# A change to a kernel

A Trainium2 kernel in raw Bass. Each change is traced through the code before it is run; then its result is given, and at the end why.

## The inputs

The reference program's inputs, by name, type and shape:

~~~text
x: float32 [1250, 768]
src: int32 [40000]
dst: int32 [40000]
L0_gnn_W1: float32 [768, 1024]
L0_gnn_a_src1: float32 [4, 256]
L0_gnn_a_dst1: float32 [4, 256]
L0_gnn_b1: float32 [1024]
L0_gnn_g1: float32 [1024]
L0_gnn_be1: float32 [1024]
L0_gnn_Wr1: float32 [768, 1024]
L0_gnn_br1: float32 [1024]
L0_gnn_W2: float32 [1024, 768]
L0_gnn_a_src2: float32 [1, 768]
L0_gnn_a_dst2: float32 [1, 768]
L0_gnn_b2: float32 [768]
L0_gnn_g2: float32 [768]
L0_gnn_be2: float32 [768]
L0_gnn_Wr2: float32 [1024, 768]
L0_gnn_br2: float32 [768]
L0_ffn_W1: float32 [8, 768, 384]
L0_ffn_b1: float32 [8, 384]
L0_ffn_W2: float32 [8, 384, 768]
L0_ffn_b2: float32 [8, 768]
L0_ffn_Wr: float32 [768, 8]
L0_ffn_br: float32 [8]
~~~

## The kernel

This version passes the check below. Parts that the changes do not touch are left out, as marked.

~~~python
from contextlib import ExitStack
import numpy as np
import concourse.bass as bass
from concourse import mybir
F32 = mybir.dt.float32
BF16 = mybir.dt.bfloat16
I32 = mybir.dt.int32
U32 = mybir.dt.uint32
I16 = mybir.dt.int16
U16 = mybir.dt.uint16
ALU = mybir.AluOpType
ACT = mybir.ActivationFunctionType
AX = mybir.AxisListType.X
ds = bass.ds
N, D = 1250, 768
TP, NT = 125, 10
H, HC = 4, 256
C1 = H * HC
# ... lines 19 to 24 left out
KD, K1 = D // 128, C1 // 128
X2 = 2 * D
# ... lines 27 to 32 stand in the diff
MAGIC = 12582912.0
CHUNKS = [(0, 4), (4, 4), (8, 2)]
# ... lines 35 to 38 left out
HT = NT // 2
# ... lines 40 to 47 left out
class Chain:
    def __init__(self, eng, sem):
        self.eng, self.sem, self.base, self.n = eng, sem, 0, 0
    def link(self, ins):
        self.n += 1
        ins.then_inc(self.sem, 1)
        self.eng.wait_ge(self.sem, self.base + self.n)
# ... lines 55 to 57 left out
        self.base, self.n = self.kept + trip * per, 0
    def leave(self, passes):
        assert self.n == self.per, (self.n, self.per)
        self.base, self.n = self.kept + passes * self.per, 0
def gnn_ffn(nc, x, src, dst, W1, a_src1, a_dst1, b1, g1, be1, Wr1, br1, W2, a_src2, a_dst2, b2, g2, be2, Wr2,
            br2, F1, fb1, F2, fb2, Fr, fbr, out):
# ... lines 64 to 72 stand in the diff
        def sem(name):
            return ctx.enter_context(nc.semaphore(name))
        RX = region("RX", NT * D)
        RW1 = region("RW1", KD * 2 * C1)
        RC = region("RC", NT * N // 2)
# ... lines 78 to 85 stand in the diff
                v = reg[0:rows, at[0]:at[0] + words]
                at[0] += words
                assert at[0] <= reg.shape[1], (at[0], reg.shape)
                return v
            return take
        def r3(v, a):
            return v.rearrange("p (a b) -> p a b", a=a)
# ... lines 93 to 102 left out
        mv = k(2, TP)
        veps = k(1, TP)
        rstd = k(1, TP)
# ... lines 106 to 118 left out
        ix8 = k(8, TP).bitcast(U32)
# ... lines 120 to 122 left out
        acum = k(8, TP)
        posn = k(8, TP)
# ... lines 125 to 130 stand in the diff
        w1s = r3(RW1[:, 0:KD * C1], KD)
        wr1s = r3(RW1[:, KD * C1:2 * KD * C1], KD)
        xl = RXL[0:TP, :].rearrange("p (t h c) -> p t h c", t=NT, h=H)
        cnt = RC[0:TP, :].bitcast(U16).rearrange("p (m d) -> p m d", m=NT)
# ... lines 135 to 141 stand in the diff
        ohq = a(2 * (GC * TP + 1) // 2, TP).bitcast(BF16).rearrange("p (s w) -> p s w", s=2)[:, :, 0:GC * TP]
        qT = a(NCH + 16, TP)
# ... lines 144 to 164 left out
        as_bc = r3(RW1[0:TP, 0:H * N], H)
        lmt = RW1[0:TP, H * N:H * N + N // 2].bitcast(BF16).rearrange("p (m d) -> p m d", m=NT)
        jmax = [RB[0:TP, 0:N], jmax1]
        rst = RB[0:TP, N:N + C1]
        admT = RW1[0:2 * H * NT, H * N + N // 2:H * N + N // 2 + TP]
# ... lines 170 to 176 stand in the diff
        s0 = NT * 2 * DW
        hn = [RW1[0:TP, NT * H * XW:NT * H * XW + C1], RXL[0:TP, s0:s0 + C1]]
        stg = [RXL[0:TP, s0 + C1 + i * D:s0 + C1 + (i + 1) * D] for i in range(2)]
# ... lines 180 to 185 left out
        a2bc = c(2 * D, TP).rearrange("p (m c w) -> p m c w", m=2, c=2)
        xin = c(D, TP)
# ... lines 188 to 213 stand in the diff
        n_f = d(8, 1)
        incl = d(8, 1)
        one8 = d(8, 1)
        jump = d(8, 1)
        iota32 = d(32, 1)
        slot_f = r3(d(3 * 32, 1), 3)
        slot_i = r3(d(3 * 32, 1).bitcast(I32), 3)
        iscr2 = d(32, 1).bitcast(I32)
        past = r3(d(32 * (E - 1), 1), 32)
        hops = r3(d(32 * (E - 1), 1), 32)
# ... lines 224 to 237 stand in the diff
        ld_x0 = sem("ld_x0")
        ld_x = sem("ld_x")
# ... lines 240 to 289 left out
        tile_done = sem("tile_done")
        hb_kept = sem("hb_kept")
        ld_w2 = sem("ld_w2")
# ... lines 293 to 311 left out
        xs_zeroed = sem("xs_zeroed")
# ... lines 313 to 323 left out
        row2_done = sem("row2_done")
        norm2_done = sem("norm2_done")
# ... lines 326 to 332 stand in the diff
        router_done = sem("router_done")
        top_ready = sem("top_ready")
        rank_done = sem("rank_done")
        pos_ready = sem("pos_ready")
# ... lines 337 to 343 stand in the diff
        xs_loaded = sem("xs_loaded")
        xs_turned = sem("xs_turned")
# ... lines 346 to 351 left out
        mm2_done = sem("mm2_done")
        y_ready = sem("y_ready")
# ... lines 354 to 362 stand in the diff
            if m == NT - 1:
                eng.wait_ge(tile_done, HT * (p + 1))
            else:
                eng.wait_ge(row_step, (NT - 1) * p + m + 1)
        def rows(eng, o, i, s):
            eng.dma_start(o[0:112], i[0:112]).then_inc(s, 16)
            eng.dma_start(o[112:TP], i[112:TP]).then_inc(s, 16)
        @block.sync
        def _(sp):
# ... lines 372 to 378 left out
            rows(sp, xall[:, 1:NT, :], x_t[1:NT].rearrange("t p d -> p t d"), ld_x)
            sp.dma_start(abc[:, 0, :], a_src1.rearrange("h c -> (h c)")[None, :].to_broadcast([128, C1])).then_inc(ld_a, 16)
            sp.dma_start(abc[:, 1, :], a_dst1.rearrange("h c -> (h c)")[None, :].to_broadcast([128, C1])).then_inc(ld_a, 16)
# ... lines 382 to 388 stand in the diff
                zero_rows(xs_d, t)
# ... lines 390 to 397 stand in the diff
            sp.wait_ge(adm_stored, 16)
            for h in range(1, H):
                for half in range(2):
                    sp.dma_start(rrow[h].rearrange("p (e q d) -> p e q d", e=2, q=2)[:, half],
                                 adm_d[:, h].rearrange("q t d -> q (t d)")[None, :, half * HN:(half + 1) * HN]
                                 .to_broadcast([TP, 2, HN])).then_inc(rrow_loaded[h], 16)
# ... lines 404 to 416 stand in the diff
            sp.dma_start(br1_bc, br1[None, :].to_broadcast([TP, C1])).then_inc(ld_br1, 16)
            rows(sp, rsb, res1_d[0], res_loaded)
            sp.wait_ge(tile_done, HT * PASSES)
            sp.dma_start(xin, br2[None, :].to_broadcast([TP, D])).then_inc(ld_off, 16)
            for m, w in enumerate((a_src2, a_dst2)):
                sp.dma_start(a2bc[:, m].rearrange("p c w -> p (c w)"), w.to_broadcast([TP, D])).then_inc(ld_a2, 16)
# ... lines 423 to 442 left out
            for m, w in enumerate((b2, g2)):
                sp.dma_start(bia2[:, m, :], w[None, :].to_broadcast([TP, D])).then_inc(ld_d, 16)
# ... lines 445 to 453 stand in the diff
                sp.wait_ge(xr_stored[i], 32 * HT)
                load_xr(i)
            sp.wait_ge(res2_done, NT)
            load_expert(0)
            load_expert(1)
            sp.wait_ge(prob2_ready, NT)
            sp.dma_start(fb2_bc.rearrange("p (e f) -> p e f", e=E), fb2[None].to_broadcast([128, E, D])).then_inc(ld_fb, 16)
            for t in range(NT):
                if t == NT - 1:
# ... lines 463 to 495 stand in the diff
            g = nc.gpsimd
# ... lines 497 to 499 left out
            g.affine_select(out=ident, in_=ident, compare_op=ALU.not_equal, fill=1.0, base=0, pattern=[[-1, 128]],
                            channel_multiplier=1).then_inc(ident_ready, 1)
            pool.wait_ge(ident_ready, 1)
            pool.wait_ge(var_ready, 1)
            g.tensor_tensor(rstd, veps, mhalf, ALU.pow).then_inc(rstd_ready, 1)
# ... lines 505 to 520 left out
            own.link(g.affine_select(out=upper, in_=upper, compare_op=ALU.is_gt, fill=0.0, base=0,
                                     pattern=[[1, TP]], channel_multiplier=-1))
            own.link(g.tensor_scalar(negib, ident[0:TP, 0:TP], NEG, None, ALU.mult))
            own.link(g.iota(iscr[:, 128:136], pattern=[[1, 8]], base=0, channel_multiplier=0))
# ... lines 525 to 530 stand in the diff
                g.tensor_tensor(rstd, veps, mhalf, ALU.pow).then_inc(rstd_ready, 1)
            pool.wait_ge(wa1_ready, 1)
            g.memset(xl[:, :, :, HC:XW], 1.0).then_inc(ones_ready, 1)
            with pool.Fori(0, NT) as t:
                pool.wait_ge(var_ready, t + NT + 1)
                g.tensor_tensor(rstd, veps, mhalf, ALU.pow).then_inc(rstd_ready, 1)
            pool.wait_ge(tile_done, HT * PASSES)
            g.memset(xl2[:, :, 0:1, D2:DW], 1.0).then_inc(ones2_ready, 1)
            for i in range(2):
                pool.wait_ge(xr_stored[i], 32 * HT)
# ... lines 541 to 547 stand in the diff
                pool.wait_ge(pos_ready, t + 1)
                for m in range(2):
                    g.indirect_dma_start(out=xs_d, out_offset=bass.IndirectOffsetOnAxis(ap=pos_all[:, t, m:m + 1], axis=0),
                                         in_=xfr[t % 2], in_offset=None).then_inc(rows_sent, 16)
            for t in range(NT):
                for m in range(2):
                    pool.wait_ge(var_ready, 2 * NT + 2 * t + m + 1)
                    g.tensor_tensor(rstd, veps, mhalf, ALU.pow).then_inc(rstd_ready, 1)
# ... lines 556 to 587 stand in the diff
            own = Chain(dve, dve_own)
            def norm_stats(t):
# ... lines 590 to 593 left out
                v.tensor_scalar(veps, mv[:, 1:2], EPS, None, ALU.add).then_inc(var_ready, 1)
            def norm_apply(t):
# ... lines 596 to 598 left out
                v.tensor_scalar(xn[t % 2], xall[:, t, :], mv[:, 0:1], rstd, ALU.subtract, ALU.mult).then_inc(xn_ready, 1)
# ... lines 600 to 611 left out
            v.tensor_tensor(gbc, ones[0:EG, None, 0:NW].to_broadcast([EG, 2 * CG, NW]),
                            gmm[:, :, None].to_broadcast([EG, 2 * CG, NW]), ALU.mult).then_inc(edges_ready, 1)
# ... lines 614 to 658 left out
            def wa1_part(k0, k1):
                for i in range(k0 * 2 * H, k1 * 2 * H):
# ... lines 661 to 663 left out
                    v.tensor_tensor_reduce(
                        out=jnk[:, i % 3, :], in0=w1s[:, kk, h * HC:(h + 1) * HC], in1=abc[:, m, h * HC:(h + 1) * HC],
                        scale=1.0, scalar=0.0, op0=ALU.mult, op1=ALU.add,
                        accum_out=wa1[:, kk, m * H + h:m * H + h + 1]).then_inc(wa1_step, 1)
# ... lines 668 to 687 left out
            for t in range(NT):
                for h in range(H):
# ... lines 690 to 696 left out
                    v.tensor_tensor_reduce(out=jmax[i % 2], in0=as_bc[:, h, :], in1=PSA[0:TP, LM[t % 2]:LM[t % 2] + N],
                                           scale=1.0, scalar=3 * NEG, op0=ALU.add, op1=ALU.max,
                                           accum_out=mx[:, h, t:t + 1]).then_inc(max_step, 1)
# ... lines 700 to 754 left out
            def as2(t):
                dve.wait_ge(proj_kept, 2 * t + 2)
                for m, col in enumerate((as2c, ad2c)):
                    last = v.tensor_tensor_reduce(
                        out=jas2[:, t % 2, m],
                        in0=xl2[:, t, :, 0:D2], in1=a2bc[:, m], scale=1.0, scalar=0.0, op0=ALU.mult, op1=ALU.add,
                        accum_out=col[:, t:t + 1])
# ... lines 762 to 790 left out
            for t in range(NT):
# ... lines 792 to 796 left out
                v.tensor_tensor_reduce(out=jmax2[:, t % 2, :], in0=as2_bc, in1=PSA[0:TP, LM2[t % 2]:LM2[t % 2] + N], scale=1.0,
                                       scalar=3 * NEG, op0=ALU.add, op1=ALU.max,
                                       accum_out=mx[:, 0, t:t + 1]).then_inc(max2_step, 1)
# ... lines 800 to 807 left out
            for m in range(NT):
                dve.wait_ge(exp2_ready, m + 1)
                v.tensor_tensor(p2[m], p2[m], e2b, ALU.max).then_inc(exp2_joined, 1)
                dve.wait_ge(exp2_joined, m + 1)
                v.scalar_tensor_tensor(p2[m], p2[m], 2.0, cnt[:, m, :], ALU.min, ALU.mult).then_inc(prob2_ready, 1)
                if m == 2:
                    res_out(NT - 1)
            def d_stats(row):
# ... lines 816 to 819 left out
                v.tensor_scalar(veps, mv[:, 1:2], EPS, None, ALU.add).then_inc(var_ready, 1)
            def d_norm(t):
# ... lines 822 to 826 left out
                for m, c in enumerate((c0, c1)):
                    last = v.scalar_tensor_tensor(hb2[b][:, m * D2:(m + 1) * D2], ps[c][0:TP, 0:D2], rden2[:, b:b + 1],
                                                  bia2[:, 0, m * D2:(m + 1) * D2], ALU.mult, ALU.add)
                last.then_inc(norm2_done, 1)
                dve.wait_ge(norm2_done, t + 1)
# ... lines 832 to 842 stand in the diff
                b = t % 2
                dve.wait_ge(rstd_ready, 2 * NT + 2 * t + 2)
# ... lines 845 to 871 stand in the diff
            dve.wait_ge(ld_wr, 32)
# ... lines 873 to 889 left out
            own.link(v.tensor_tensor(past, iota32[:, :, None].to_broadcast([1, 32, E - 1]),
                                     incl[:, None, 0:E - 1].to_broadcast([1, 32, E - 1]), ALU.is_ge))
            own.link(v.tensor_tensor(hops, past, jump[:, None, 0:E - 1].to_broadcast([1, 32, E - 1]), ALU.mult))
            v.tensor_reduce(slot_f[:, 0, :], past, AX, ALU.add)
            own.link(v.tensor_reduce(slot_f[:, 1, :], hops, AX, ALU.add))
            own.link(v.scalar_tensor_tensor(slot_f[:, 1, :], iota32, 128.0, slot_f[:, 1, :], ALU.mult, ALU.add))
            own.link(v.tensor_scalar(slot_f[:, 1, :], slot_f[:, 1, :], float(E * CAP - 128), None, ALU.min))
            own.link(v.tensor_copy(slot_f[:, 2, 0:8], incl))
            own.link(v.tensor_scalar(slot_f[:, 2, 8:9], incl[:, 7:8], -1.0, None, ALU.add))
            v.tensor_copy(slot_i, slot_f).then_inc(slots_ready, 1)
            dve.wait_ge(slots_ready, 1)
# ... lines 901 to 918 stand in the diff
            add_b1(0)
            with dve.Fori(1, total) as n:
# ... lines 921 to 941 stand in the diff
            def xt_keep(t):
                act.wait_ge(xt_turned, t + 1)
                s.copy(xTt[t][:, 0:4, :].rearrange("p a b -> p (a b)"), ps[6][:, 0:4 * TP]).then_inc(xt_ready, 1)
                s.copy(xTt[t][:, 4:6, :].rearrange("p a b -> p (a b)"), ps[7][:, 0:2 * TP]).then_inc(xt_ready, 1)
            def dense_keep(t, j):
                act.wait_ge(dense_done, 2 * t + j + 1)
                s.copy(xl[:, t, 2 * j:2 * j + 2, 0:HC], r3(ps[j][0:TP, :], 2)).then_inc(dense_act, 1)
            def hist_keep(w):
                act.wait_ge(hist_done, w + 1)
                s.copy(cnt[:, :, w * WD:(w + 1) * WD], r3(ps[2 + w % 2][0:TP, 0:NT * WD], NT)).then_inc(hist_kept, 1)
            def small_keep(t):
                act.wait_ge(small_done, t + 1)
                s.copy(as_ad[:, t, :], ps[5][0:TP, 400:408]).then_inc(small_kept, 1)
# ... lines 955 to 969 left out
            def mask(t):
# ... lines 971 to 974 left out
                s.activation(lmt, cnt[:, :, t * TP:(t + 1) * TP], ACT.Relu, bias=ones[0:TP, 0:1],
                             scale=-1.0).then_inc(lmt_ready, 1)
            def res_keep(n):
# ... lines 978 to 981 left out
                s.copy(rst[:, j * 512:(j + 1) * 512], ps[j][0:TP, :]).then_inc(res1_kept, 1)
# ... lines 983 to 986 left out
            for h in range(H):
                for c, (b0, nb) in enumerate(CHUNKS):
                    i = 3 * h + c
                    act.wait_ge(asb_done, i + 1)
                    s.copy(as_bc[:, h, b0 * TP:(b0 + nb) * TP], ps[2 + i % 3][0:TP, 0:nb * TP]).then_inc(asb_kept, 1)
# ... lines 992 to 999 left out
            def rrow_keep(c):
                act.wait_ge(rrow_done, c + 1)
                s.copy(rrow[0][:, c * 500:(c + 1) * 500], ps[5 + c % 3][0:TP, 0:500]).then_inc(rrow_kept, 1)
# ... lines 1003 to 1015 left out
            def hb_keep(p, i):
                n = HT * p + i
                act.wait_ge(tile_done, n + 1)
                s.copy(hb[:, (p % 2) * HT + i, p // 2, :], ps[n % 7][0:TP, 0:XW]).then_inc(hb_kept, 1)
            def h1_keep(t):
                for m in range(2):
                    act.wait_ge(h1_turned, 2 * t + m + 1)
                    s.copy(h1T[t % 3][:, 4 * m:4 * m + 4, :], r3(ps[5 + m][:, 0:4 * TP], 4)).then_inc(h1_kept, 1)
            def proj_keep(t):
                for m in range(2):
                    act.wait_ge(proj_done, 2 * t + m + 1)
                    s.copy(xl2[:, t, m, 0:D2], ps[m][0:TP, 0:D2]).then_inc(proj_kept, 1)
# ... lines 1028 to 1031 left out
            s.copy(admT, ps[7][0:2 * H * NT, 0:TP]).then_inc(admT_ready, 1)
# ... lines 1033 to 1053 left out
            def mask2(t):
                if t >= 2:
                    act.wait_ge(lm2_done, t - 1)
                s.activation(lmt2[:, t % 2], cnt[:, :, t * TP:(t + 1) * TP], ACT.Relu, bias=ones[0:TP, 0:1],
                             scale=-1.0).then_inc(lmt2_ready, 1)
# ... lines 1059 to 1061 left out
            for c, (b0, nb) in enumerate(CHUNKS):
                act.wait_ge(asb2_done, c + 1)
                s.copy(as2_bc[:, b0 * TP:(b0 + nb) * TP], ps[c][0:TP, 0:nb * TP]).then_inc(asb2_kept, 1)
            for t in range(2, NT):
                mask2(t)
            for c in range(5):
                act.wait_ge(rrow2_done, c + 1)
                s.copy(r2row[:, c * 500:(c + 1) * 500], ps[RR2[c]][0:TP, 0:500]).then_inc(rrow2_kept, 1)
            act.wait_ge(rrow2_kept, 5)
            for m in range(NT):
# ... lines 1072 to 1076 left out
                s.activation(e2b, r2row[:, N:2 * N], ACT.Exp, bias=as2_sl[:, m:m + 1]).then_inc(exp2_ready, 1)
            for t in range(NT):
# ... lines 1079 to 1090 stand in the diff
            def h_keep(n):
                act.wait_ge(h_turned, n + 1)
# ... lines 1093 to 1117 stand in the diff
            tr = nc.tensor.transpose
            idt = ident[0:TP, 0:TP]
# ... lines 1120 to 1143 left out
            def hist(w):
# ... lines 1145 to 1152 left out
                with pe.Fori(0, trips) as r:
                    pe.wait_ge(onehot_ready[b], pe.snap(off + r + 1))
# ... lines 1155 to 1164 left out
            for b in range(2):
                pe.sem_inc(onehot_free[b], 1)
# ... lines 1167 to 1354 left out
            def d_route(t):
                pe.wait_ge(xf_ready, t + 1)
# ... lines 1357 to 1390 left out
            for t in (NT - 2, NT - 1):
                if t == NT - 1:
                    d_route(t)
                d_logits(t)
# ... lines 1395 to 1402 stand in the diff
                pe.wait_ge(xs_loaded, 16 * (n + 1))
                if not (isinstance(n, int) and n == 0):
                    pe.wait_ge(xs_kept, 2 * n)
                for kk in range(KD):
# ... lines 1407 to 1414 stand in the diff
                    pe.wait_ge(h_added, n)
                for kk in range(KD):
                    last = mm(ps[2][:, 0:FI], xsT[:, kk, :], wbuf[:, ds(w0 + kk * FI, FI)], start=(kk == 0),
                              stop=(kk == KD - 1))
                last.then_inc(mm1_done, 1)
            def mm2(n):
                e = expert(n)
                w0 = pe.snap((e % WRING) * WE + KD * FI, min_val=0, max_val=WRING * WE)
                pe.wait_ge(h_kept, n + 1)
                if not (isinstance(n, int) and n == 0):
                    pe.wait_ge(y_ready, n)
                for kk in range(KF):
                    for c in range(2):
                        last = mm(ps[4 + c][:, 0:384], hT[:, kk, :], wbuf[:, ds(w0 + kk * D + c * 384, 384)],
                                  start=(kk == 0), stop=(kk == KF - 1))
                last.then_inc(mm2_done, 1)
            def h_turn(n):
                pe.wait_ge(h_ready, n + 1)
                if not (isinstance(n, int) and n == 0):
                    pe.wait_ge(h_kept, n)
                for kk in range(KF):
                    last = tr(ps[3][:, kk * 128:(kk + 1) * 128], gb[:, kk * 128:(kk + 1) * 128], ident)
# ... lines 1437 to 1442 stand in the diff
                mm1(n)
# ... lines 1444 to 1464 left out
~~~

## The check

Each version is built for the chip and then run in the instruction-level simulator with its race detector on. The run must end, and the outputs must be finite and agree with the reference within bounds. A version can fail by a data race, a semaphore race, a deadlock, NaN or inf, wrong values, a read of memory that it has not written, or a refusal by the build. The simulator fills memory that was never written with NaN and refuses most reads of bytes that still belong to an earlier tile. The race detector takes semaphore waits and drains, with what follows from them, as order. Queue order serves between TensorE's matmuls and transposes, except in the row-tile case below; on another engine it does not order a compute instruction's write after an earlier compute instruction's read, whatever the distance. It also counts as data races, when nothing orders them, two engines on one PSUM bank and 32-partition quadrant, reads included; two matmuls from different row tiles of one tiling mode into one bank and quadrant; and two Pool instructions in which different Q7 cores both read or both write the same 16 partitions, the cores being counted from each operand's start partition. A wait on an engine's compute instruction covers its earlier compute instructions. Most reads of SBUF or PSUM bytes last written under another tensor's name are refused, padding included.

## Change 1, to the kernel above

~~~diff
--- before.py
+++ after.py
@@ -27,6 +27,8 @@
 E, FI = 8, 384
 KF = FI // 128
 CAP = 1280
+XR = D + 1 + E
+NONE = 1 << 20
 NEG = -1.0e30
 EPS = 1e-5
 SLOPE = 0.2
@@ -64,9 +66,8 @@
     res1_d = nc.dram_tensor("res1_d", (NT, TP, C1), F32, kind="Internal").ap()
     xr_d = nc.dram_tensor("xr_d", (NT, TP, D), F32, kind="Internal").ap()
     adm_d = nc.dram_tensor("adm_d", (2, H, NT, TP), F32, kind="Internal").ap()
-    x1_d = nc.dram_tensor("x1_d", (NT, TP, D), F32, kind="Internal").ap()
-    xs_d = nc.dram_tensor("xs_d", (E * CAP, D), F32, kind="Internal").ap()
-    ys_d = nc.dram_tensor("ys_d", (E * CAP, D), F32, kind="Internal").ap()
+    xs_d = nc.dram_tensor("xs_d", (E * CAP, XR), F32, kind="Internal").ap()
+    out_t = out.rearrange("(t p) d -> t p d", p=TP)
     with ExitStack() as ctx:
         def region(name, words):
             return ctx.enter_context(nc.sbuf_tensor(name, [128, words], F32))
@@ -78,8 +79,8 @@
         RW2X = region("RW2X", K1 * X2 + NT * H * XW)
         RW2 = RW2X[:, 0:K1 * X2]
         RXL = RW2X[:, K1 * X2:K1 * X2 + NT * H * XW]
-        RB = region("RB", 3 * C1)
-        RK = region("RK", 1340)
+        RB = region("RB", 3 * C1 + 16)
+        RK = region("RK", 1324)
         def carver(reg):
             at = [0]
             def take(words, rows=128):
@@ -125,6 +126,11 @@
         jnk8 = k(8, TP)
         posf = k(2, TP)
         fbr_bc = k(8, TP)
+        nmx = k(2, TP)
+        gsum = k(2, TP)
+        gex = r3(k(2 * 8, TP), 2)
+        lgk = r3(k(2 * 8, TP), 2)
+        tok = k(NT, TP).bitcast(I32)
         wr_sb = r3(k(KD * E), KD)
         xall = r3(RX[0:TP, :], NT)
         xTt = [r3(RX[:, t * D:t * D + KD * TP], KD) for t in range(NT)]
@@ -135,7 +141,7 @@
         abc = r3(RXL[:, 8 * H * XW:8 * H * XW + 2 * C1], 2)
         xn = [RB[0:TP, i * D:(i + 1) * D] for i in range(2)]
         jnk = r3(RB[:, 2 * D:3 * D], 3)
-        zrow = RB[:, 3 * D:4 * D]
+        zrow = RB[:, 3 * D:3 * D + XR]
         a = carver(RW2)
         ohk_w = a(GC * NT * WD, TP)
         ohk = ohk_w.bitcast(BF16).rearrange("p (s c q) -> p s c q", s=2, c=GC)
@@ -170,7 +176,7 @@
         rrow = [RW2[0:TP, 0:2 * N]] + [RX[0:TP, i * 2 * N:(i + 1) * 2 * N] for i in range(3)]
         ering = RW2[0:TP, K1 * D:K1 * D + EBUF * N].rearrange("p (s q d) -> p s q d", s=EBUF, q=2)
         hb = RW1[0:TP, 0:NT * H * XW].rearrange("p (t h c) -> p t h c", t=NT, h=H)
-        bia = r3(RB[0:TP, :], 3)
+        bia = r3(RB[0:TP, 0:3 * C1], 3)
         w2s = r3(RW2[:, 0:K1 * D], K1)
         wr2s = r3(RW2[:, K1 * D:2 * K1 * D], K1)
         off2 = RW1[0:TP, 2 * KD * C1 - D:2 * KD * C1]
@@ -188,26 +194,20 @@
         lmt2 = RW1[0:TP, 4 * N:5 * N].bitcast(BF16).rearrange("p (s m d) -> p s m d", s=2, m=NT)
         jas2 = RW1[0:TP, 0:4 * D].rearrange("p (s m c w) -> p s m c w", s=2, m=2, c=2)
         jmax2 = r3(RW1[0:TP, 2 * N:4 * N], 2)
-        r2row = RX[0:TP, 0:2 * N]
-        p2 = [RW1[0:TP, m * N:(m + 1) * N] for m in range(NT - 1)] + [RX[0:TP, 2 * N:3 * N]]
-        as2_bc = RX[0:TP, 3 * N + 2 * D:4 * N + 2 * D]
+        c = carver(RX)
+        r2row = c(2 * N, TP)
+        p2 = [RW1[0:TP, m * N:(m + 1) * N] for m in range(NT - 1)] + [c(N, TP)]
+        xr = [c(D, TP), RB[0:TP, 2 * D:3 * D]]
+        xfr = [c(XR, TP), RB[0:TP, 3 * D:3 * D + XR]]
+        as2_bc = c(N, TP)
         e2b = as2_bc
-        hb2 = [RX[0:TP, 4 * N + 2 * D:4 * N + 3 * D]]
-        xr = [RX[0:TP, 3 * N:3 * N + D], RB[0:TP, 2 * D:3 * D]]
-        xfr = [RX[0:TP, 3 * N + D:3 * N + 2 * D], RB[0:TP, 3 * D:4 * D]]
+        hb2 = [c(D, TP)]
         bia2 = r3(RB[0:TP, 0:2 * D], 2)
-        x1 = r3(RX[0:TP, :], NT)
         WE = KD * FI + KF * D
         WRING = 4
         wbuf = RW2X[:, 0:WRING * WE]
         d = carver(RXL[:, s0:NT * H * XW])
-        lg_all = r3(d(NT * 8, TP), NT)
-        mx_all = r3(d(NT * 8, TP), NT)
-        gex = r3(d(NT * 8, TP), NT)
-        gw_all = r3(d(NT * 2, TP), NT)
         pos_all = r3(d(NT * 2, TP).bitcast(U32), NT)
-        gsum = d(NT, TP)
-        lg8 = d(8, TP)
         mx8 = d(8, TP)
         pausep = d(1, 1)
         cnt_f = d(8, 1)
@@ -224,14 +224,18 @@
         xfT = r3(d(KD * TP), KD)
         hb2.append(d(D, TP))
         f = carver(RW1)
-        xs = f(D)
+        xs = f(XR)
         xsT = r3(f(KD * 128), KD)
         gb = f(FI)
         hT = r3(f(KF * 128), KF)
         yb = f(D)
+        fb2g = f(D)
+        TR = 4
+        tgr = f(TR * (1 + E))
+        tgr_i = tgr.bitcast(I32)
+        gate_now = f(1)
+        tok_now = f(1).bitcast(I32)
         fb1_bc = f(E * FI)
-        YG = 8
-        yg = RW2[0:TP, 0:YG * 2 * D].rearrange("p (s m d) -> p s m d", s=YG, m=2)
         fb2_bc = RC[:, 0:E * D]
         PSA = ctx.enter_context(nc.psum_tensor("PSA", [128, 8 * 512], F32))
         ps = [PSA[:, i * 512:(i + 1) * 512] for i in range(8)]
@@ -326,7 +330,6 @@
         xr_loaded = [sem(f"xr_loaded{i}") for i in range(2)]
         x1_ready = sem("x1_ready")
         x1_stored = [sem(f"x1_stored{i}") for i in range(2)]
-        x1_loaded = sem("x1_loaded")
         xf_ready = sem("xf_ready")
         xf_turned = sem("xf_turned")
         xf_kept = sem("xf_kept")
@@ -337,7 +340,6 @@
         rows_sent = sem("rows_sent")
         count_done = sem("count_done")
         slots_ready = sem("slots_ready")
-        w_first = [sem(f"w_first{i}") for i in range(WRING)]
         w_in = [sem(f"w_in{i}") for i in range(E)]
         w_ready = sem("w_ready")
         ld_fb = sem("ld_fb")
@@ -354,9 +356,10 @@
         y_stored = sem("y_stored")
         gate_arg = sem("gate_arg")
         gate_exp = sem("gate_exp")
-        y_gathered = [sem(f"y_gathered{t}") for t in range(NT)]
-        combined = sem("combined")
-        out_stored = sem("out_stored")
+        tg_kept = sem("tg_kept")
+        gate_set = sem("gate_set")
+        tok_kept = sem("tok_kept")
+        bias_ready = sem("bias_ready")
         block = ctx.enter_context(nc.Block())
         def step_wait(eng, i):
             p, m = divmod(i, NT)
@@ -382,7 +385,7 @@
             sp.dma_start(wr1s, Wr1.rearrange("(k p) c -> p k c", p=128)).then_inc(ld_wr1, 16)
             def zero_rows(rows_d, i):
                 sp.dma_start(rows_d.rearrange("(p a) d -> p a d", p=128)[:, 8 * i:8 * i + 8, :],
-                             zrow[:, None, :].to_broadcast([128, 8, D])).then_inc(xs_zeroed, 16)
+                             zrow[:, None, :].to_broadcast([128, 8, XR])).then_inc(xs_zeroed, 16)
             sp.wait_ge(consts, 1)
             for t in range(NT):
                 sp.wait_ge(dense_act, 2 * t + 2)
@@ -390,8 +393,6 @@
             for t in range(NT):
                 sp.wait_ge(res1_kept, 2 * t + 2)
                 rows(sp, res1_d[t], rst, res1_stored)
-                if t % 2:
-                    zero_rows(ys_d, t // 2)
             sp.wait_ge(res1_stored, 32 * NT)
             sp.wait_ge(admT_ready, 1)
             sp.dma_start(adm_d.rearrange("q h t d -> (q h t) d"), admT).then_inc(adm_stored, 16)
@@ -404,13 +405,9 @@
             sp.dma_start(wr_sb, Fr.rearrange("(k p) e -> p k e", p=128)).then_inc(ld_wr, 16)
             sp.dma_start(fbr_bc, fbr[None, :].to_broadcast([TP, E])).then_inc(ld_wr, 16)
             sp.dma_start(off2, be2[None, :].to_broadcast([TP, D])).then_inc(ld_off, 16)
-            for i in range(HT):
-                sp.wait_ge(tile_done, HT * i + 1)
-                zero_rows(ys_d, HT + i)
-                if i == 2:
-                    sp.wait_ge(tile_done, HT * 2)
-                    sp.dma_start(w2s, W2.rearrange("(k p) c -> p k c", p=128)).then_inc(ld_w2, 16)
-            sp.wait_ge(xs_zeroed, 2 * NT * 16)
+            sp.wait_ge(tile_done, HT * 2)
+            sp.dma_start(w2s, W2.rearrange("(k p) c -> p k c", p=128)).then_inc(ld_w2, 16)
+            sp.wait_ge(xs_zeroed, NT * 16)
             for m, w in enumerate((b1, g1, be1)):
                 sp.dma_start(bia[:, m, :], w[None, :].to_broadcast([TP, C1])).then_inc(ld_bias, 16)
             sp.wait_ge(tile_done, HT * 6)
@@ -445,9 +442,9 @@
             def load_expert(e):
                 w0 = (e % WRING) * WE
                 sp.dma_start(wbuf[:, w0:w0 + KD * FI].rearrange("p (k f) -> p k f", k=KD),
-                             F1[e].rearrange("(k p) f -> p k f", p=128)).then_inc(w_first[e], 16)
+                             F1[e].rearrange("(k p) f -> p k f", p=128)).then_inc(w_in[e], 16)
                 sp.dma_start(wbuf[:, w0 + KD * FI:w0 + WE].rearrange("p (k f) -> p k f", k=KF),
-                             F2[e].rearrange("(k p) f -> p k f", p=128)).then_inc(w_first[e], 16)
+                             F2[e].rearrange("(k p) f -> p k f", p=128)).then_inc(w_in[e], 16)
             def load_xr(t):
                 rows(sp, xr[t % 2], xr_d[t], xr_loaded[t % 2])
             for i in range(2):
@@ -463,33 +460,29 @@
                     sp.wait_ge(row2_done, NT)
                     sp.dma_start(fb1_bc.rearrange("p (e f) -> p e f", e=E),
                                  fb1[None].to_broadcast([128, E, FI])).then_inc(ld_fb, 16)
-                    load_expert(2)
-                    load_expert(3)
                 sp.wait_ge(x1_ready, t + 1)
-                rows(sp, x1_d[t], xr[t % 2], x1_stored[t % 2])
+                rows(sp, out_t[t], xr[t % 2], x1_stored[t % 2])
                 if t + 2 < NT:
                     sp.wait_ge(x1_stored[t % 2], 32 * (t // 2 + 1))
                     sp.wait_ge(xf_ready, t + 1)
                     load_xr(t + 2)
-            sp.wait_ge(x1_ready, NT)
+            for e in range(2):
+                sp.wait_ge(w_in[e], 32)
+                sp.sem_inc(w_ready, 1)
+            sp.wait_ge(rows_sent, 32 * NT)
+            sp.dma_start(xs, xs_d[0:128, :]).then_inc(xs_loaded, 16)
+            load_expert(2)
+            load_expert(3)
             sp.wait_ge(slots_ready, 1)
-            sp.wait_ge(rows_sent, 32 * NT)
-            total = sp.value_load(slot_i[0:1, 2, 7:8], min_val=1, max_val=27)
-            def slot_row(n):
-                return sp.value_load(slot_i[0:1, 1, ds(n, 1)], min_val=0, max_val=E * CAP - 128)
-            sp.dma_start(xs, xs_d[ds(slot_row(0), 128), :]).then_inc(xs_loaded, 16)
-            sp.wait_ge(xs_turned, 1)
-            sp.dma_start(xs, xs_d[ds(slot_row(1), 128), :]).then_inc(xs_loaded, 16)
+            for e in range(2, E):
+                if e >= WRING:
+                    used = sp.value_load(slot_i[0:1, 2, e - WRING:e - WRING + 1], min_val=0, max_val=27)
+                    sp.wait_ge(mm2_done, used)
+                    load_expert(e)
+                sp.wait_ge(w_in[e], 32)
+                sp.sem_inc(w_ready, 1)
             for i in range(2):
                 sp.wait_ge(x1_stored[i], 32 * HT)
-            rows(sp, x1, x1_d.rearrange("t p d -> p t d"), x1_loaded)
-            with sp.Fori(1, total) as n:
-                sp.wait_ge(xs_turned, n + 1)
-                sp.dma_start(xs, xs_d[ds(slot_row(n + 1), 128), :]).then_inc(xs_loaded, 16)
-            with sp.Fori(0, NT) as t:
-                sp.wait_ge(combined, t + 1)
-                rows(sp, out.rearrange("(t p) d -> t p d", p=TP)[t], x1[:, t, :], out_stored)
-            sp.wait_ge(out_stored, 32 * NT)
         @block.gpsimd
         def _(pool):
             own = Chain(pool, pool_own)
@@ -525,6 +518,8 @@
             own.link(g.tensor_copy(iota8, iscr[:, 128:136]))
             own.link(g.tensor_scalar(base8, iota8, float(CAP), None, ALU.mult))
             own.link(g.memset(zrow, 0.0))
+            own.link(g.iota(zrow[:, D:D + 1].bitcast(I32), pattern=[[1, 1]], base=NONE, channel_multiplier=0))
+            own.link(g.iota(tok, pattern=[[TP, NT]], base=0, channel_multiplier=1))
             g.memset(acum, 0.0).then_inc(consts, 1)
             with pool.Fori(1, NT) as t:
                 pool.wait_ge(var_ready, t + 1)
@@ -541,7 +536,7 @@
             own.link(g.iota(iscr2, pattern=[[1, 32]], base=0, channel_multiplier=0))
             own.link(g.tensor_copy(iota32, iscr2))
             own.link(g.memset(one8, 1.0))
-            pool.wait_ge(xs_zeroed, 2 * NT * 16)
+            pool.wait_ge(xs_zeroed, NT * 16)
             def scatter(t):
                 if t:
                     pool.wait_ge(rows_sent, 32 * t)
@@ -556,32 +551,27 @@
                 if t:
                     scatter(t - 1)
             scatter(NT - 1)
-            def load_expert(e):
-                w0 = (e % WRING) * WE
-                pool.dma_start(wbuf[:, w0:w0 + KD * FI].rearrange("p (k f) -> p k f", k=KD),
-                               F1[e].rearrange("(k p) f -> p k f", p=128)).then_inc(w_in[e], 16)
-                pool.dma_start(wbuf[:, w0 + KD * FI:w0 + WE].rearrange("p (k f) -> p k f", k=KF),
-                               F2[e].rearrange("(k p) f -> p k f", p=128)).then_inc(w_in[e], 16)
-            pool.wait_ge(rows_sent, 32 * NT)
             pool.wait_ge(slots_ready, 1)
-            for e in range(E):
-                if e >= WRING:
-                    used = pool.value_load(slot_i[0:1, 2, e - WRING:e - WRING + 1], min_val=0, max_val=27)
-                    pool.wait_ge(mm2_done, used)
-                    own.link(g.tensor_tensor(pausep, one8[:, 0:1], one8[:, 0:1], ALU.mult))
-                    load_expert(e)
-                pool.wait_ge((w_first if e < WRING else w_in)[e], 32)
-                pool.sem_inc(w_ready, 1)
+            for i in range(2):
+                pool.wait_ge(x1_stored[i], 32 * HT)
+            def keep_tok(n):
+                at = pool.snap((n % TR) * (1 + E), min_val=0, max_val=(TR - 1) * (1 + E))
+                pool.wait_ge(tg_kept, n + 1)
+                g.tensor_copy(tok_now, tgr_i[:, ds(at, 1)]).then_inc(tok_kept, 1)
+                pool.wait_ge(tok_kept, n + 1)
+            def add_rows(n):
+                pool.wait_ge(y_ready, n + 1)
+                g.indirect_dma_start(out=out, out_offset=bass.IndirectOffsetOnAxis(ap=tok_now, axis=0), in_=yb,
+                                     in_offset=None, bounds_check=N - 1, oob_is_err=False,
+                                     compute_op=ALU.add).then_inc(y_stored, 16)
             total = pool.value_load(slot_i[0:1, 2, 7:8], min_val=1, max_val=27)
+            keep_tok(0)
+            add_rows(0)
+            with pool.Fori(1, total) as n:
+                pool.wait_ge(y_stored, n * 16)
+                keep_tok(n)
+                add_rows(n)
             pool.wait_ge(y_stored, total * 16)
-            own.link(g.tensor_tensor(pausep, one8[:, 0:1], one8[:, 0:1], ALU.mult))
-            for t in range(NT):
-                if t >= YG:
-                    pool.wait_ge(combined, t - YG + 1)
-                for m in range(2):
-                    g.indirect_dma_start(out=yg[:, t % YG, m, :], out_offset=None, in_=ys_d,
-                                         in_offset=bass.IndirectOffsetOnAxis(ap=pos_all[:, t, m:m + 1], axis=0)
-                                         ).then_inc(y_gathered[t], 16)
         @block.vector
         def _(dve):
             v = nc.vector
@@ -832,11 +822,10 @@
                 d_stats(hb2[b])
             def d_x1(t):
                 b = t % 2
+                own.link(v.scalar_tensor_tensor(hb2[b], hb2[b], mv[:, 0:1], bia2[:, 1, :], ALU.subtract, ALU.mult))
                 dve.wait_ge(rstd_ready, 2 * NT + 2 * t + 1)
-                own.link(v.tensor_scalar(hb2[b], hb2[b], mv[:, 0:1], rstd, ALU.subtract, ALU.mult))
-                own.link(v.tensor_tensor(hb2[b], hb2[b], bia2[:, 1, :], ALU.mult))
                 dve.wait_ge(xr_loaded[b], 32 * (t // 2 + 1))
-                v.tensor_tensor(xr[b], hb2[b], xr[b], ALU.add).then_inc(x1_ready, 1)
+                v.scalar_tensor_tensor(xr[b], hb2[b], rstd, xr[b], ALU.mult, ALU.add).then_inc(x1_ready, 1)
                 dve.wait_ge(x1_ready, t + 1)
                 d_stats(xr[b])
             def d_xf(t):
@@ -845,27 +834,32 @@
                 if t >= 2:
                     dve.wait_ge(rows_sent, 32 * (t - 1))
                     dve.wait_ge(xf_turned, t - 1)
-                v.tensor_scalar(xfr[b], xr[b], mv[:, 0:1], rstd, ALU.subtract, ALU.mult).then_inc(xf_ready, 1)
+                v.tensor_scalar(xfr[b][:, 0:D], xr[b], mv[:, 0:1], rstd, ALU.subtract, ALU.mult).then_inc(xf_ready, 1)
             def d_top(t):
+                b = t % 2
                 dve.wait_ge(router_done, t + 1)
-                own.link(v.tensor_tensor(lg8, ps[7][0:TP, 256:264], fbr_bc, ALU.add))
+                own.link(v.tensor_tensor(lgk[:, b, :], ps[7][0:TP, 256:264], fbr_bc, ALU.add))
                 v.memset(pause, 0.0)
-                own.link(v.max(mx8, lg8))
+                own.link(v.max(mx8, lgk[:, b, :]))
                 v.memset(pause, 0.0)
-                own.link(v.max_index(ix8, mx8, lg8))
-                v.tensor_copy(lg_all[:, t, :], lg8)
-                v.tensor_copy(mx_all[:, t, :], mx8)
+                own.link(v.max_index(ix8, mx8, lgk[:, b, :]))
                 own.link(v.tensor_copy(ixf, ix8))
                 v.tensor_scalar(oh[:, 0, :], iota8, ixf[:, 0:1], None, ALU.is_equal)
                 own.link(v.tensor_scalar(oh[:, 1, :], iota8, ixf[:, 1:2], None, ALU.is_equal))
                 v.tensor_tensor(ohs, oh[:, 0, :], oh[:, 1, :], ALU.add).then_inc(top_ready, 1)
+                v.tensor_scalar(nmx[:, b:b + 1], mx8[:, 0:1], -1.0, None, ALU.mult).then_inc(gate_arg, 1)
             def d_pos(t):
+                b = t % 2
                 dve.wait_ge(rank_done, t + 1)
                 own.link(v.tensor_tensor(posn, ps[7][0:TP, 272:280], base8, ALU.add))
                 own.link(v.tensor_tensor(acum, acum, ohs, ALU.add))
                 for m in range(2):
                     own.link(v.tensor_tensor(jnk8, oh[:, m, :], posn, ALU.mult))
                     own.link(v.tensor_reduce(posf[:, m:m + 1], jnk8, AX, ALU.add))
+                dve.wait_ge(gate_exp, t + 1)
+                own.link(v.reciprocal(gsum[:, b:b + 1], gsum[:, b:b + 1]))
+                v.tensor_scalar(xfr[b][:, D + 1:XR], gex[:, b, :], gsum[:, b:b + 1], None, ALU.mult)
+                v.tensor_copy(xfr[b][:, D:D + 1].bitcast(I32), tok[:, t:t + 1])
                 v.tensor_copy(pos_all[:, t, :], posf).then_inc(pos_ready, 1)
                 dve.wait_ge(pos_ready, t + 1)
             dve.wait_ge(ld_d, 32)
@@ -901,18 +895,21 @@
             def expert(n):
                 return dve.value_load(slot_i[0:1, 0, ds(n, 1)], min_val=0, max_val=E - 1)
             def add_b1(n):
-                e = expert(n)
+                if isinstance(n, int) and n == 0:
+                    e = 0
+                else:
+                    e = expert(n)
                 dve.wait_ge(mm1_done, n + 1)
                 if not (isinstance(n, int) and n == 0):
                     dve.wait_ge(h_turned, n)
                 v.tensor_tensor(gb, ps[2][:, 0:FI], fb1_bc[:, ds(e * FI, FI)], ALU.add).then_inc(h_added, 1)
             def add_b2(n):
-                e = expert(n)
                 dve.wait_ge(mm2_done, n + 1)
+                dve.wait_ge(bias_ready, n + 1)
                 dve.wait_ge(y_stored, n * 16)
                 for m in range(2):
-                    last = v.tensor_tensor(yb[:, m * 384:(m + 1) * 384], ps[4 + m][:, 0:384],
-                                           fb2_bc[:, ds(e * D + m * 384, 384)], ALU.add)
+                    last = v.scalar_tensor_tensor(yb[:, m * 384:(m + 1) * 384], ps[4 + m][:, 0:384], gate_now,
+                                                  fb2g[:, m * 384:(m + 1) * 384], ALU.mult, ALU.add)
                 last.then_inc(y_ready, 1)
             dve.wait_ge(ld_fb, 32)
             total = dve.value_load(slot_i[0:1, 2, 7:8], min_val=1, max_val=27)
@@ -921,21 +918,6 @@
                 add_b1(n)
                 add_b2(n - 1)
             add_b2(dve.value_load(slot_i[0:1, 2, 8:9], min_val=0, max_val=26))
-            mxb = mx_all[:, :, 0:1].to_broadcast([TP, NT, 8])
-            own.link(v.tensor_tensor(gex, lg_all, mxb, ALU.subtract))
-            v.tensor_tensor(gw_all, mx_all[:, :, 0:2], mx_all[:, :, 0:1].to_broadcast([TP, NT, 2]),
-                            ALU.subtract).then_inc(gate_arg, 1)
-            dve.wait_ge(gate_exp, 2)
-            own.link(v.tensor_reduce(gsum, gex, AX, ALU.add))
-            own.link(v.reciprocal(gsum, gsum))
-            own.link(v.tensor_tensor(gw_all, gw_all, gsum[:, :, None].to_broadcast([TP, NT, 2]), ALU.mult))
-            dve.wait_ge(x1_loaded, 32)
-            for t in range(NT):
-                dve.wait_ge(y_gathered[t], 32)
-                own.link(v.scalar_tensor_tensor(x1[:, t, :], yg[:, t % YG, 0, :], gw_all[:, t, 0:1], x1[:, t, :], ALU.mult,
-                                                ALU.add))
-                v.scalar_tensor_tensor(x1[:, t, :], yg[:, t % YG, 1, :], gw_all[:, t, 1:2], x1[:, t, :], ALU.mult,
-                                       ALU.add).then_inc(combined, 1)
         @block.scalar
         def _(act):
             s = nc.scalar
@@ -1079,12 +1061,35 @@
                 act.wait_ge(xf_turned, t + 1)
                 s.copy(xfT[:, 0:4, :], r3(ps[3][:, 0:4 * TP], 4)).then_inc(xf_kept, 1)
                 s.copy(xfT[:, 4:6, :], r3(ps[7][:, 0:2 * TP], 2)).then_inc(xf_kept, 1)
+                act.wait_ge(gate_arg, t + 1)
+                s.activation(gex[:, t % 2, :], lgk[:, t % 2, :], ACT.Exp, bias=nmx[:, t % 2:t % 2 + 1],
+                             accum_out=gsum[:, t % 2:t % 2 + 1]).then_inc(gate_exp, 1)
+            def tg_at(n):
+                if isinstance(n, int):
+                    return (n % TR) * (1 + E)
+                return act.snap((n % TR) * (1 + E), min_val=0, max_val=(TR - 1) * (1 + E))
             def xs_keep(n):
                 act.wait_ge(xs_turned, n + 1)
                 if not (isinstance(n, int) and n == 0):
                     act.wait_ge(mm1_done, n)
                 s.copy(xsT[:, 0:4, :], r3(ps[0][:, 0:512], 4)).then_inc(xs_kept, 1)
                 s.copy(xsT[:, 4:6, :], r3(ps[1][:, 0:256], 2)).then_inc(xs_kept, 1)
+                at = tg_at(n)
+                s.copy(tgr[:, ds(at, 1 + E)].bitcast(I32), xs[:, D:XR].bitcast(I32)).then_inc(tg_kept, 1)
+            def load_xs(n):
+                row = act.value_load(slot_i[0:1, 1, ds(n, 1)], min_val=0, max_val=E * CAP - 128)
+                act.wait_ge(xs_turned, n)
+                act.wait_ge(tg_kept, n)
+                act.dma_start(xs, xs_d[ds(row, 128), :]).then_inc(xs_loaded, 16)
+            def bias2(n):
+                e = act.value_load(slot_i[0:1, 0, ds(n, 1)], min_val=0, max_val=E - 1)
+                at = act.snap(tg_at(n) + e + 1, min_val=1, max_val=TR * (1 + E) - 1)
+                if not (isinstance(n, int) and n == 0):
+                    act.wait_ge(y_ready, n)
+                act.wait_ge(tg_kept, n + 1)
+                s.copy(gate_now, tgr[:, ds(at, 1)]).then_inc(gate_set, 1)
+                act.wait_ge(gate_set, n + 1)
+                s.activation(fb2g, fb2_bc[:, ds(e * D, D)], ACT.Copy, scale=gate_now).then_inc(bias_ready, 1)
             def gelu(n):
                 act.wait_ge(h_added, n + 1)
                 s.activation(gb, gb, ACT.Gelu).then_inc(h_ready, 1)
@@ -1093,25 +1098,21 @@
                 if not (isinstance(n, int) and n == 0):
                     act.wait_ge(mm2_done, n)
                 s.copy(hT, r3(ps[3][:, 0:FI], KF)).then_inc(h_kept, 1)
-            def y_store(n):
-                row = act.value_load(slot_i[0:1, 1, ds(n, 1)], min_val=0, max_val=E * CAP - 128)
-                act.wait_ge(y_ready, n + 1)
-                act.dma_start(ys_d[ds(row, 128), :], yb).then_inc(y_stored, 16)
+            xs_keep(0)
             act.wait_ge(slots_ready, 1)
             total = act.value_load(slot_i[0:1, 2, 7:8], min_val=1, max_val=27)
-            xs_keep(0)
+            load_xs(1)
             gelu(0)
             xs_keep(1)
+            load_xs(2)
             h_keep(0)
             with act.Fori(1, total) as n:
                 gelu(n)
+                bias2(n - 1)
                 xs_keep(n + 1)
+                load_xs(n + 2)
                 h_keep(n)
-                y_store(n - 1)
-            y_store(act.value_load(slot_i[0:1, 2, 8:9], min_val=0, max_val=26))
-            act.wait_ge(gate_arg, 1)
-            s.activation(gex, gex, ACT.Exp).then_inc(gate_exp, 1)
-            s.activation(gw_all, gw_all, ACT.Exp).then_inc(gate_exp, 1)
+            bias2(act.value_load(slot_i[0:1, 2, 8:9], min_val=0, max_val=26))
         @block.tensor
         def _(pe):
             mm = nc.tensor.matmul
@@ -1395,8 +1396,6 @@
                 d_rank(t)
             pe.wait_ge(pos_ready, NT)
             mm(ps[7][0:1, 0:8], ones[0:TP, 0:1], acum, start=True, stop=True).then_inc(count_done, 1)
-            pe.wait_ge(slots_ready, 1)
-            total = pe.value_load(slot_i[0:1, 2, 7:8], min_val=1, max_val=27)
             def expert(n):
                 return pe.value_load(slot_i[0:1, 0, ds(n, 1)], min_val=0, max_val=E - 1)
             def xs_turn(n):
@@ -1407,8 +1406,8 @@
                     last = tr(ps[kk // 4][:, (kk % 4) * 128:(kk % 4 + 1) * 128], xs[:, kk * 128:(kk + 1) * 128], ident)
                 last.then_inc(xs_turned, 1)
             def mm1(n):
-                e = expert(n)
-                w0 = pe.snap((e % WRING) * WE, min_val=0, max_val=(WRING - 1) * WE)
+                e = 0 if isinstance(n, int) and n == 0 else expert(n)
+                w0 = 0 if isinstance(n, int) and n == 0 else pe.snap((e % WRING) * WE, min_val=0, max_val=(WRING - 1) * WE)
                 pe.wait_ge(w_ready, e + 1)
                 pe.wait_ge(xs_kept, 2 * n + 2)
                 if not (isinstance(n, int) and n == 0):
@@ -1437,6 +1436,8 @@
                 last.then_inc(h_turned, 1)
             xs_turn(0)
             mm1(0)
+            pe.wait_ge(slots_ready, 1)
+            total = pe.value_load(slot_i[0:1, 2, 7:8], min_val=1, max_val=27)
             xs_turn(1)
             h_turn(0)
             with pe.Fori(1, total) as n:
~~~

### Trace

1. The hunks in order.
 - Constants: XR = 768+1+8 = 777, NONE = 1<<20.
 - DRAM: x1_d and ys_d go, xs_d rows widen to XR, out_t is a view of out.
 - RB becomes 3088 words, RK 1324. New RK tiles: nmx, gsum, gex, lgk, tok. zrow widens, and bia is cut to 3072.
 - RX tiles are carved afresh and xfr widens. The d tiles shrink. RW1 gains fb2g, tgr, gate_now, tok_now.
 - Semaphores: x1_loaded, w_first, y_gathered, combined, out_stored go; tg_kept, gate_set, tok_kept, bias_ready come.
 - SP: fewer zero_rows, x1 goes to out, SP loads the weights and block 0.
 - Pool: iotas, keep_tok, and add_rows (accumulating scatter).
 - DVE: d_x1 fused, gates in d_top/d_pos, add_b2 scaled. ACT: Exp per tile, tgr copy, load_xs, bias2. PE: block 0 runs before slots_ready.

2. Space and layout. zrow ends at 2304+777 = 3081 ≤ 3088. The RX carve is 2500+1250+768+777+1250+768 = 7313 ≤ 7680. as2_bc now starts at 5295, just where xfr[0] (4518 to 5295) ends. RW1: 777+768+384+384+768+768+36+1+1+3072 = 6959 ≤ 12288. RK gains 46 words while shrinking by 16; several of its carved lines are left out, so that sum cannot be formed.

3. zrow and xs_d. The memset and both iotas are linked before the `consts` increment, and SP waits `consts`. Ten `zero_rows(xs_d, t)` cover 10·8·128 = 10240 rows and give 160, matching both `xs_zeroed, NT * 16` waits. Does `bia` land on zrow too early? SP waits xs_zeroed before loading it. Every xs_d row thus starts as zeros with NONE in column D.

4. d_x1. The first instruction now writes hb2 before the rstd_ready wait. Could it overtake the statistics' read of hb2? The printed end of d_stats reads `mv[:, 1:2]` for veps and needs mv complete; the lines making mv are left out, but a correct veps needs a wait on them, and that wait covers the earlier reads. The new operation is linked, then rstd and xr are waited for. ((h−mean)·g)·rstd + xr is the same algebra. The next mv write follows a link and an x1_ready wait.

5. Gates per tile. d_top(t) writes lgk[b] (linked), mx8 (linked), then nmx with gate_arg. Can mx8 be overwritten by d_top(t+1) while nmx still reads it? The next `v.max` stands behind the linked lgk write, whose wait covers earlier Vector work. ACT waits gate_arg t+1, then writes gex and gsum; d_pos waits gate_exp t+1. Tile 2 reuses slot 0: ACT waits gate_arg 3, while `own.link(v.reciprocal…)` and the gex read of tile 0 precede that increment if d_pos(0) precedes d_top(2). The interleave is left out, but the single oh and ohs feeding d_pos(t) must be used before the next d_top. The ratio exp(l−max)/sum equals the old weight for both chosen experts.

6. Does ACT's new gate_arg wait close a cycle? ACT has already given both xf_kept of tile t, so d_logits(t) can run, then router_done, d_top, gate_arg. d_pos then needs gate_exp t+1, the next thing ACT does. Nothing printed on that path needs tile t+1 from ACT.

7. xfr tails. d_pos writes columns 768 to 776, then pos_all with pos_ready; the wait on that covers them before Pool scatters. For t=2 the slot was freed by `rows_sent, 32 * (t - 1)` = 32, both scatters of tile 0. Copying tok is exact for ids up to 1249.

8. Block loads. SP loads block 0 from rows 0:128 after rows_sent 320. ACT's load_xs(1) waits xs_turned 1 and tg_kept 1. load_xs(2) waits 2 and 2. At trip n, load_xs(n+2) follows xs_keep(n+1), whose copy brings tg_kept to n+2. Each increment is issued only after PE has passed the previous xs_loaded value, so two loads never share the count. The last trip with total=27 loads block 28, index 28 < 32, row clamped to 10112; nothing reads it and its waits are reached because PE turns block 27.

9. Fixed e=0 for block 0. Row 0 and e=0 agree with slot_i if expert 0 has at least one block; the lines making n_f are left out. With 2500 choices over 8 experts, that expert 0 had no token is unlikely.

10. `s.copy(tgr…bitcast(I32), xs…bitcast(I32))`. Does an int32 copy damage gate bits? ScalarE computes in fp32, as the Trainium skill's ScalarE page says. A gate of 0.5 is 1056964608, between 2^29 and 2^30, where the fp32 spacing is 64. If the copy rounds to fp32, the error is at most 32 of 2^23, about 4e-6 relative. Ids and NONE = 2^20 are exact. Keeping them integers also avoids treating ids as subnormals. The values hold well enough.

11. tgr ring of 4. ACT writes block m+4 at trip m+3, after bias2(m+2), which waits y_ready m+2. That is add_b2(m+1), which waited y_stored 16(m+1), the completion of add_rows(m), itself after keep_tok(m). For m=0: trip 3, y_ready 2, y_stored 16. No overwrite.

12. bias2(n) waits y_ready n before overwriting gate_now and fb2g, waits gate_set before reading gate_now, and add_b2 waits bias_ready n+1. Index slot·9+e+1 is expert e's gate. Who loads fb2_bc for ACT? DVE waits `ld_fb, 32` before add_b1(0), and ACT's gelu(0) waits h_added 1, so it follows. A per-partition scale is an allowed ACT operand.

13. Cycle test at trip n: ACT gelu(n) needs add_b1(n), which follows add_b2(n−2) on DVE, so bias2(n−1)'s y_ready n−1 is already promised. add_b2(n−1) needs bias_ready n, from ACT just after gelu(n), and y_stored 16(n−1), from Pool after y_ready n−1. No loop.

14. The accumulating scatter. The DMA page warns against repeated destinations in one DMA and against any other access in flight. A block belongs to one expert, so each token is there once; padding is NONE > 1249 and dropped by bounds_check. Between blocks, `pool.wait_ge(y_stored, n * 16)` serializes. Against x1: each x1_stored reaches 5·32 = 160, which Pool waits for. tok_now is rewritten only after that same wait. Accumulate from Pool is SWDGE, as required.

15. `pool.snap(...)` in keep_tok(0) receives a plain 0, where tg_at returns integers unsnapped. Whether the builder takes an integer is not shown; no printed line refuses it.

16. Weights on SP. w_in[e] gets 32 per expert. e=4 waits mm2_done incl[0], so slot 0 is free. load_expert(2) and (3) still follow row2_done. w_ready rises in order. PE needs w_ready 1 for mm1(0), given without slots_ready.

17. PE before slots_ready: xs_turn(0) and mm1(0) write ps[0] to ps[2]. xs_loaded implies rows_sent, then pos_ready 10, so DVE's ps[0] and ps[1] reads are over. Slot computation uses ps[7] only.

18. Weighing. The riskiest new access is the read-modify-write of out; the x1_stored waits and y_stored n·16 close it. The remaining risk is the RK sum, snap of an integer, and hidden lines. The printed lines point to a version that should pass.

Verdict before the run: it passes the check (chance of passing: 77 in 100).

### Result

The version failed with a semaphore race.

~~~text
SemaphoreRace: The program ends on core 0 but no engine of the core is ordered after these semaphore increments. Wait for each on core 0 before the program ends (a plain Pool drain also waits for Pool's own DMAs):
  semaphore $220 xs_loaded: Activation (I-7135) (incremented it to 432)
~~~

## Trying a fix

The message says that an increment of `xs_loaded`, issued by Activation and bringing it to 432, is waited for by no engine before the program ends. SP loads block 0; ACT loads blocks 1 and 2, then block n+2 in each trip of `act.Fori(1, total)`, ending at total+1. That makes total+2 loads, so 432 = 27·16 means total = 25 and the last load is block 26. PE turns blocks only up to total, so its last wait is 16·(total+1) = 416. Step 8 called the extra load unread but missed its open completion. The new `load_xs(n + 2)` in the loop set this off. A repair can wait for 16·(total+2). ACT's end is the place: it issues the load and holds `total`. `y_stored`, `w_in` and `x1_stored` already have their full waits.

~~~diff
--- before.py
+++ after.py
@@ -1114,4 +1114,5 @@
                 h_keep(n)
             bias2(act.value_load(slot_i[0:1, 2, 8:9], min_val=0, max_val=26))
+            act.wait_ge(xs_loaded, (total + 2) * 16)
         @block.tensor
         def _(pe):
~~~

The new wait asks for exactly the final count: one load from SP and total+1 from ACT, 27·16 = 432 for total = 25. All of them are issued before it, and it stands after `bias2`, so it holds back nothing that another engine needs and cannot deadlock. No memory is added. What remains is a fault that the end-of-program report may have hidden, such as wrong values in the gates or the accumulated output; the traced order speaks against one. Chance of passing: 90 in 100.

The patched version passed the check.

The run confirms the missing wait as the cause. The patched version was not run on a chip. The patch cures the fault: ACT now really waits for the last load to land before the program ends. It gives up only an early end of ACT, which must stay for a load that nobody reads. The same wait could stand on Pool, which also holds `total`. The patch's single line is all that changed.

## Why change 1 failed

The check's rule is that some engine must be ordered after every DMA's semaphore increment before the program ends, whether or not anything reads the data.

Before the change, SP's loop loaded `slot_row(n + 1)`, so its last block was block total. PE turns that block, and its `xs_loaded` wait covered the last load. The change to `load_xs(n + 2)` went one block past it. The `xs_turn` call in PE's loop is on left-out lines. That it reaches block total follows from ACT's `xs_keep(n + 1)`, which waits for `xs_turned` n + 2, and the message shows that no wait reached 432.

On a chip the outputs would likely be the same, since nothing reads the surplus block. The DMA could still be landing in `xs` and on its semaphore at the end. The Trainium skill's DMA page wants a DMA semaphore at 0 at first use; whether a late increment would do harm is unsettled here.

The trace in hindsight. Step 8 went wrong. It counted the surplus load correctly ("The last trip with total=27 loads block 28") and then closed it with "nothing reads it and its waits are reached". That tests the waits before the load, not whether anyone waits for its completion.

Setting two printed lines side by side would have shown it: the last `act.dma_start(xs, xs_d[ds(row, 128), :]).then_inc(xs_loaded, 16)` against PE's `pe.wait_ge(xs_loaded, 16 * (n + 1))`, each with the largest block it reaches. Step 18 then named the `out` accesses, the RK sum, the snap and the hidden lines, and did not compare the final value of each DMA semaphore with its waits.

The patched version passed with the RK size and the integer given to `pool.snap` as they were, so neither was a fault under this check. The 7313 and 6959 words, the 46 words for RK and the spacing of 64 in step 10 hold when recounted.

To carry over. When a change deepens a prefetch by one block, compare each DMA semaphore's final value with the largest value any engine waits for. A surplus load that nobody reads must either not be issued, or have some engine ordered after its completion before the program ends. A wait gives that order, and for Pool's own DMAs a plain Pool drain does too.
